# A change to a kernel

A Trainium2 kernel in raw Bass. Each change is traced through the code before it is run; then its result is given, and at the end why.

## The inputs

From the reference program:

~~~python
kernel_name = 'mk_prb_d1_jaxref_r8_bd78e9'
~~~

The reference program's inputs, by name, type and shape:

~~~text
L0_attn_x: float32 [4, 512, 256]
L0_attn_Wq: float32 [256, 256]
L0_attn_Wk: float32 [64, 256]
L0_attn_Wv: float32 [64, 256]
L0_attn_memory: float32 [64, 64]
L0_attn_memory_norm: float32 [64, 1]
L0_attn_memory_weight: float32 [1]
L0_ffn_router_w: float32 [256, 8]
L0_ffn_w1: float32 [8, 256, 1024]
L0_ffn_w2: float32 [8, 512, 256]
L0_ffn_w_gate: float32 [256, 1024]
L0_ffn_w_up: float32 [256, 1024]
L0_ffn_w_down: float32 [1024, 256]
~~~

## The kernel

This version passes the check below. Parts that the changes do not touch are left out, as marked.

~~~python
from contextlib import ExitStack
import numpy as np
import concourse.bass as bass
from concourse import mybir
F32 = mybir.dt.float32
BF16 = mybir.dt.bfloat16
F32R = mybir.dt.float32r
I32 = mybir.dt.int32
U32 = mybir.dt.uint32
ALU = mybir.AluOpType
ACT = mybir.ActivationFunctionType
X_AXIS = mybir.AxisListType.X
P = 128
def wait(eng, sem, value):
    if isinstance(value, int) and value <= 0:
        return
    eng.wait_ge(sem, value)
def build(nc, x, wqT, wkT, wvT, memory, memory_norm, memory_weight, router_w, w1, w2, w_gate, w_up, w_down, out):
    BATCH, SEQ, D = x.shape
    T = BATCH * SEQ
    NT = T // P
    KD = D // P
    DKV = wkT.shape[1]
    DH = 8
    H = DKV // DH
    G = D // DKV
    ST = SEQ // P
    STEPS = BATCH * H
    E, _, F2 = w1.shape
    F = F2 // 2
    FS = w_gate.shape[1]
    TOPK = 2
    TILES = (T * TOPK + E * (P - 1)) // P
    SLOTS = TILES * P
# ... lines 35 to 44 left out
    assert (D, DKV, H, G, ST, E, F, FS, TILES) == (256, 64, 8, 4, 4, 8, 512, 1024, 39)
    q_stacks = nc.dram_tensor("q_stacks", [G, H, R, T], BF16, kind="Internal").ap()
    k_stacks = nc.dram_tensor("k_stacks", [H, R, T], BF16, kind="Internal").ap()
    slot_x = nc.dram_tensor("slot_x", [SLOTS, D], F32, kind="Internal").ap()
    slot_y = nc.dram_tensor("slot_y", [SLOTS, D], F32, kind="Internal").ap()
    x_rows = x.rearrange("b s d -> (b s) d")
    out_rows = out.rearrange("b s d -> (b s) d")
    with ExitStack() as ctx:
        def sb(name, shape, dt=F32):
            return ctx.enter_context(nc.sbuf_tensor(name, shape, dt))
        def sem(name):
            return ctx.enter_context(nc.semaphore(name))
        ps = ctx.enter_context(nc.psum_tensor("ps", [P, 8, 512], F32))
        acc = sb("acc", [P, NT, D])
        xn = sb("xn", [P, NT, D])
        xnT = sb("xnT", [P, KD, T])
# ... lines 61 to 66 stand in the diff
        logits = sb("logits", [P, NT, E])
        router = sb("router", [P, KD, 32])
        v_head = sb("v_head", [P, 2, ST, 32])
        ident = sb("ident", [P, P])
        before = sb("before", [P, P], BF16)
        ones = sb("ones", [P, 512], BF16)
        zeros = sb("zeros", [P, D])
# ... lines 74 to 83 left out
        iota_e = sb("iota_e", [P, E])
        iota_t = sb("iota_t", [P, TILES])
        full_at = sb("full_at", [P, NT])
        onehot = sb("onehot", [P, TOPK * NT, E], BF16)
        tiles_e = sb("tiles_e", [P, E])
        cum_a = sb("cum_a", [P, E])
        cum_b = sb("cum_b", [P, E])
        slot_f = sb("slot_f", [P, TOPK * NT])
        slot = sb("slot", [P, TOPK * NT], U32)
        expert_f = sb("expert_f", [P, TILES])
        expert = sb("expert", [P, TILES], I32)
# ... lines 95 to 102 left out
        e_x = sb("e_x", [P, 2, D])
        rank, total, run_a, run_b = [big[:, 22288 + 256 * n:22544 + 256 * n].rearrange("p (w e) -> p w e", e=E)
                                     for n in range(4)]
        gt = big[:, 23312:23440].rearrange("p (e c) -> p e c", e=E)
        le = big[:, 23440:23440 + TILES * E].rearrange("p (j e) -> p j e", e=E)
        qf = big[:, 0:4096].rearrange("p (m t) -> p m t", m=KD)
        qr = big[:, 4096:8192].rearrange("p (m t) -> p m t", m=KD)
        qc = [big[:, 8192 + 2048 * n:8192 + 2048 * (n + 1)].bitcast(BF16).rearrange("p (m t) -> p m t", m=KD)
# ... lines 111 to 114 left out
        qe = big[:, 14336:18432].rearrange("p (m t) -> p m t", m=KD)
        kc = [big[0:DKV, 18432 + 1024 * n:18432 + 1024 * (n + 1)].bitcast(BF16) for n in range(3)]
        wq_sb = big[:, 21504:22016].rearrange("p (k n) -> p k n", k=KD)
        wkv_sb = big[:, 22016:22272].rearrange("p (k n) -> p k n", k=KD)
        mtmp = big[:, 4096:6144].rearrange("p (a d) -> p a d", a=8)
        w1_sb = big[:, 0:16384].rearrange("p (e k n) -> p e k n", e=E, k=KD)
# ... lines 121 to 143 stand in the diff
        e_y = xnf[:, 3584:4096].rearrange("p (a n) -> p a n", a=2)
        gath = xnf.rearrange("p (a w n) -> p a w n", a=2, w=8)
        x_loaded = [sem(f"x_loaded{n}") for n in range(4)]
# ... lines 147 to 182 left out
        experts_known = sem("experts_known")
# ... lines 184 to 191 left out
        ones_rows = sem("ones_rows")
# ... lines 193 to 202 left out
        scores_ready = sem("scores_ready")
# ... lines 204 to 210 left out
        o_ready = sem("o_ready")
        o_added = sem("o_added")
        w12_loaded = sem("w12_loaded")
# ... lines 214 to 219 stand in the diff
        hT_in_psum = sem("hT_in_psum")
        hT_ready = sem("hT_ready")
        y_in_psum = sem("y_in_psum")
        y_ready = sem("y_ready")
        y_stored = [sem(f"y_stored{n}") for n in range(2)]
        shw_loaded = sem("shw_loaded")
        gathered = [sem(f"gathered{a}") for a in range(2)]
        s_up = sem("s_up")
        s_silu = sem("s_silu")
        s_h = sem("s_h")
# ... lines 230 to 236 left out
        w_hi_ready = sem("w_hi_ready")
# ... lines 238 to 241 left out
        NF = FS // P
# ... lines 243 to 247 left out
        def live(j):
            return not isinstance(j, int) or 0 <= j < TILES
        def over_tiles(eng, tile):
            for j in range(4):
                tile(j, j // 2, j % 2)
            with eng.Fori(2, TILES // 2 - 1) as pair:
                for a in range(2):
                    tile(pair * 2 + a, pair, a)
            for j in range(TILES // 2 * 2 - 2, TILES + 2):
# ... lines 257 to 260 left out
        NLOOP = STEPS // 4
        PAIRS = STEPS // 2
        @block.sync
        def _(sp):
# ... lines 265 to 272 left out
            sp.dma_start(router[:, :, 0:E], router_w.rearrange("(k p) n -> p k n", p=P)).then_inc(proj_loaded, 16)
            sp.dma_start(wg_sb, w_gate.rearrange("(k p) n -> p k n", p=P)).then_inc(shw_loaded, 16)
            sp.dma_start(wu_sb, w_up.rearrange("(k p) n -> p k n", p=P)).then_inc(shw_loaded, 16)
            sp.dma_start(wd_sb, w_down.rearrange("(k p) n -> p k n", p=P)).then_inc(shw_loaded, 16)
# ... lines 277 to 279 left out
                sp.dma_start(mem_w[DKV * a:DKV * (a + 1), MEMW * a:MEMW * a + DKV], memory).then_inc(mem_loaded, 16)
                sp.dma_start(mem_w[DKV * a:DKV * (a + 1), MEMW * a + DKV:MEMW * (a + 1)], memory_norm)\
                  .then_inc(mem_loaded, 16)
            sp.wait_ge(consts_ready, 1)
            sp.dma_start(slot_x.rearrange("(j p) d -> p j d", p=P),
                         zeros[:, :].unsqueeze(1).to_broadcast([P, TILES, D])).then_inc(slots_cleared, 16)
            for n in range(4):
                for half in range(2):
                    sp.dma_start(k_st[n][HALF * half + R:HALF * half + RM, :], ones[0:3, :]).then_inc(ones_rows, 16)
            for part, done in ((0, part_hi), (1, part_mid), (2, part_lo)):
                sp.wait_ge(done, 1)
                for c in range(NC):
                    if K_PART[c] == part:
                        sp.dma_start(k_stacks[:, DH * c:DH * (c + 1), :], kc[part][:, :]).then_inc(stacks_written, 16)
            for part, done in ((0, part_hi), (1, part_mid), (2, part_lo)):
                for m in range(KD):
                    sp.wait_ge(done, 2 + m)
                    for c in range(NC):
                        if Q_PART[c] == part:
                            sp.dma_start(q_stacks[2 * m:2 * m + 2, :, DH * c:DH * (c + 1), :], qc[part][:, m, :])\
                              .then_inc(stacks_written, 16)
            sp.wait_ge(stacks_written, 16 * NC * (1 + KD))
            def load_stack(b, h, n):
                for half in range(2):
                    rows = slice(HALF * half, HALF * half + R)
                    sp.dma_start(q_st[n][rows, :, :],
                                 q_stacks.rearrange("(g two) h r t -> two g h r t", two=2)[
                                     half, :, bass.ds(h, 1), :, bass.ds(b * SEQ, SEQ)].rearrange("g o r t -> r (o g) t"))\
                      .then_inc(stack_loaded[n], 16)
                    sp.dma_start(k_st[n][rows, :],
                                 k_stacks[bass.ds(h, 1), :, bass.ds(b * SEQ, SEQ)].rearrange("o r t -> r (o t)"))\
# ... lines 311 to 316 left out
                        sp.dma_start(q_st[s % 4][row:row + 1, :, :].rearrange("o g s -> o (g s)"),
                                     m_parts[8 * half:8 * half + 8, s % 2, c, :]).then_inc(m_loaded[s % 2], 16)
            sp.wait_ge(s_hused, NF)
            load_stack(0, 0, 0)
            load_stack(0, 1, 1)
            sp.wait_ge(s_hused, 2 * NF)
            load_stack(0, 2, 2)
            def steps(b, h0, last):
                for s in range(4):
                    i = b * H + (h0 + s)
                    m_rows(i, s)
                    if last and s > 0:
                        continue
                    wait(sp, scores_ready, i * 16)
# ... lines 331 to 340 left out
            def load_x(j, a):
                wait(sp, exT_in_psum, j - 1)
                sp.dma_start(e_x[:, a, :], slot_x[bass.ds(j * P, P), :]).then_inc(ex_loaded[a], 16)
# ... lines 344 to 347 left out
            def store_y(j, a):
                sp.wait_ge(y_ready, j + 1)
                sp.dma_start(slot_y[bass.ds(j * P, P), :], e_y[:, a, :]).then_inc(y_stored[a], 16)
            def tile(j, pair, a):
                if live(j + 2):
                    load_x(j + 2, a)
                if live(j - 2):
# ... lines 355 to 367 left out
        def _(pool):
            count = [0]
            def link(ins):
                count[0] += 1
                ins.then_inc(pool_step, 1)
                pool.wait_ge(pool_step, count[0])
# ... lines 374 to 398 left out
            def stage_v(i, b, h, s):
                wait(pool, pv_done, ST * (i - 1))
                first = (DH + 1) * (s % 2)
                pool.tensor_copy(v_head[:, s % 2, :, first:first + DH],
                                 v_all[:, bass.ds(b * ST, ST), bass.ds(h * DH, DH)]).then_inc(v_head_ready, 1)
            def split_m(i, s, pairs):
                a = s % 2
                pool.wait_ge(negm_ready, i + 1)
                wait(pool, m_loaded[a], pairs * 96)
                pool.tensor_tensor(m_parts[:, a, 0, :], negm[:, a, :], zeros[0:16, 0:P], ALU.subtract).then_inc(m_hi, 1)
                pool.wait_ge(m_hi, i + 1)
                pool.tensor_tensor(negr[:, a, :], negm[:, a, :], m_parts[:, a, 0, :], ALU.subtract).then_inc(m_res, 1)
                pool.wait_ge(m_res, i + 1)
                pool.tensor_tensor(m_parts[:, a, 1, :], negr[:, a, :], zeros[0:16, 0:P], ALU.subtract).then_inc(m_mid, 1)
# ... lines 413 to 415 left out
            def add_o(pair, a, b, h):
                pool.wait_ge(o_ready, pair + 1)
                place = acc[:, bass.ds(b * ST, ST), :].rearrange("p t (g c) -> p t g c", g=G)[
# ... lines 419 to 425 left out
            for n in range(NT // 2):
                pool.wait_ge(mem_used, n + 1)
                place = acc[:, 2 * n:2 * n + 2, :]
# ... lines 429 to 452 left out
            for a in range(2):
                pool.wait_ge(y_stored[a], 16 * ((TILES + 1 - a) // 2))
            for n in range(NT // 4):
                wait(pool, s_mix, 8 * (n - 1))
                for c in range(4):
                    for k in range(TOPK):
                        w = k * NT + 4 * n + c
                        pool.indirect_dma_start(
                            out=gath[:, n % 2, 2 * c + k, :], out_offset=None, in_=slot_y,
                            in_offset=bass.IndirectOffsetOnAxis(ap=slot[:, w:w + 1], axis=0)).then_inc(gathered[n % 2], 16)
        @block.scalar
        def _(act):
# ... lines 465 to 471 left out
            def copy_qk(u):
                n, part = divmod(u, 3)
# ... lines 474 to 489 left out
            act.activation(o_sb[:, 0, :], ps[:, 1, :], ACT.Copy).then_inc(lT_copied, 1)
            for half, bank in enumerate((0, 3)):
                act.wait_ge(v_in_psum, half + 1)
                act.activation(v_all[:, 8 * half:8 * half + 8, :].rearrange("p c n -> p (c n)"), ps[:, bank, :],
                               ACT.Copy).then_inc(v_copied, 1)
            act.wait_ge(qk_copied, 12)
            act.activation(kc[0], kf, ACT.Copy).then_inc(part_hi, 1)
# ... lines 497 to 500 left out
            def silu_shared(n, f):
                act.wait_ge(s_up, n * (2 * NF) + (2 * f + 1))
                wait(act, s_h, n * NF + max(f - 1, 0))
                act.activation(silu_buf[n][:, f % 2, :], ps[:, f % 2 * (1 - n), :], ACT.Silu).then_inc(s_silu, 1)
            def q_hi(m):
                act.activation(qc[0][:, m, :], qf[:, m, :], ACT.Copy).then_inc(part_hi, 1)
            def k_mid():
                act.wait_ge(residual, 1)
                act.activation(kc[1], kr, ACT.Copy).then_inc(part_mid, 1)
            def q_mid(m):
                act.wait_ge(residual, 2 + m)
                act.activation(qc[1][:, m, :], qr[:, m, :], ACT.Copy).then_inc(part_mid, 1)
# ... lines 513 to 526 left out
            def negate_max(i, s):
                act.wait_ge(maxT_in_psum, i + 1)
                wait(act, m_ready, i - 1)
                act.activation(negm[:, s % 2, :], ps[0:16, RING[MAX_AT % 3], 0:P], ACT.Copy, scale=-1.0)\
                   .then_inc(negm_ready, 1)
            def evacuate_o(pair, a):
                act.wait_ge(pv_done, 2 * ST * (pair + 1))
                wait(act, oT_in_psum, pair - 1)
                act.activation(o_sb[:, a, :], ps[:, 6, :], ACT.Copy).then_inc(o_copied, 1)
            def copy_oT(pair, a):
                act.wait_ge(oT_in_psum, pair + 1)
                wait(act, o_ready, pair - 1)
                act.activation(oT_sb[:, a, :, :].rearrange("p (w two) n -> p w (two n)", two=2),
                               ps[:, RING[OUT_AT % 3], :].rearrange("p (w n) -> p w n", n=32)[:, :, 0:2 * (DH + 1)],
                               ACT.Copy).then_inc(oT_copied, 1)
# ... lines 542 to 549 stand in the diff
                    t, g = divmod(u, G)
                    if u == 4 and not last:
                        negate_max(i + 1, s + 1)
# ... lines 553 to 560 left out
                    act.wait_ge(scores_ready, i * 16 + (u + 1))
                    if g == 0:
                        wait(act, pv_done, i * ST + (t - 1))
                    act.activation(probs[:, t % 2, g, :], ps[:, RING[turn_of(u) % 3], :], ACT.Exp, scale=SCALE)\
                       .then_inc(probs_ready, 1)
            def load_expert(n):
                act.dma_start(w1_sb[:, n, :, :], w1[n].rearrange("(k p) n -> p k n", p=P)).then_inc(w12_loaded, 16)
                act.dma_start(w2_sb[:, n, :, :], w2[n].rearrange("(k p) n -> p k n", p=P)).then_inc(w12_loaded, 16)
            LATE = {-4: (4, 5), -3: (6,), -2: (7,), -1: ()}
            negate_max(0, 0)
            for i in range(4):
                exps(0, i, first=i == 0)
                if i == 0:
                    act.wait_ge(mem_added, NT // 2)
                    act.wait_ge(stacks_written, 16 * NC * (1 + KD))
# ... lines 576 to 579 left out
            for i in range(STEPS - 4, STEPS):
                for n in LATE[i - STEPS]:
                    load_expert(n)
                exps(NLOOP - 1, i % 4, last=i == STEPS - 1)
            copy_ex(1, 1)
            evacuate_o(PAIRS - 1, 1)
# ... lines 586 to 601 stand in the diff
                act.activation(e_silu[:, a, :], ps[:, 4 * a, :], ACT.Silu).then_inc(silu_done, 1)
            def copy_y(j, pair, a):
                act.wait_ge(y_in_psum, j + 1)
# ... lines 605 to 617 stand in the diff
                    copy_y(j - 2, pair - 1, a)
                if isinstance(j, int) and j == 3:
                    load_shared()
            over_tiles(act, tile)
            split_w(1)
# ... lines 623 to 629 stand in the diff
                    split_w(m + 2)
                act.wait_ge(s_h, FIRST + m + 1)
                wait(act, s_hused, FIRST + m - 2 if m > 2 else 0)
                act.activation(h_hi[m % 3], h_full[m % 3], ACT.Copy).then_inc(h_hi_ready, 1)
        @block.vector
        def _(dve):
            count = [0]
            def link(ins):
                count[0] += 1
                ins.then_inc(dve_step, 1)
                dve.wait_ge(dve_step, count[0])
            for n in range(4):
                tiles = range(4 * n, 4 * n + 4)
                part = slice(4 * n, 4 * n + 4)
# ... lines 644 to 650 left out
                dve.tensor_scalar_add(meanvar[:, part, 1], meanvar[:, part, 1], EPS).then_inc(var_ready, 1)
                dve.wait_ge(sd_ready, n + 1)
                link(dve.reciprocal(rstd[:, part], sd[:, part]))
                link(dve.tensor_tensor(sd[:, part], rstd[:, part], rstd[:, part], ALU.mult))
                link(dve.tensor_tensor(sd[:, part], sd[:, part], meanvar[:, part, 1], ALU.mult))
                link(dve.tensor_scalar(sd[:, part], sd[:, part], -0.5, 1.5, ALU.mult, ALU.add))
                link(dve.tensor_tensor(rstd[:, part], rstd[:, part], sd[:, part], ALU.mult))
                for c in tiles:
                    dve.tensor_scalar(xn[:, c, :], acc[:, c, :], meanvar[:, c, 0:1], rstd[:, c:c + 1],
                                      ALU.subtract, ALU.mult).then_inc(xn_ready, 1)
            dve.wait_ge(logits_in_psum, 1)
            dve.tensor_copy(logits[:, :, :].rearrange("p (g t) e -> p g t e", g=4),
                            ps[:, 2, :].rearrange("p (t g e) -> p g t e", t=4, g=4)[:, :, :, 0:E])\
# ... lines 664 to 671 left out
            dve.tensor_tensor(score[:, 1, :], top[:, :, 1], top[:, :, 0], ALU.subtract).then_inc(gap_ready, 1)
# ... lines 673 to 675 left out
            dve.tensor_tensor(onehot[:, :, :],
                              choice[:, :, :].rearrange("p k c -> p (k c)").unsqueeze(2).to_broadcast([P, W, E]),
                              iota_e[:, :].unsqueeze(1).to_broadcast([P, W, E]), ALU.is_equal)\
               .then_inc(onehot_ready, 1)
            def res(n, f, r, c):
                dve.wait_ge(part_hi, n)
                dve.tensor_tensor(r, f, c, ALU.subtract).then_inc(residual, 1)
            def low(n, r, c, out_part):
                dve.wait_ge(part_mid, n)
                dve.wait_ge(residual, n)
                dve.tensor_tensor(out_part, r, c, ALU.subtract).then_inc(part_lo, 1)
# ... lines 687 to 712 left out
            def count_tiles():
# ... lines 714 to 727 left out
                dve.tensor_scalar_min(expert[:, :], expert_f[:, :], float(E - 1)).then_inc(experts_known, 1)
# ... lines 729 to 746 left out
            def shared_h(n, f):
                dve.wait_ge(s_silu, n * NF + (f + 1))
                dve.wait_ge(s_up, n * (2 * NF) + (2 * f + 2))
                wait(dve, s_hused, n * NF + max(f - 1, 0))
                dve.tensor_tensor(h_buf[n][:, f % 2, :], silu_buf[n][:, f % 2, :],
                                  ps[:, 1 if n == 1 else 2 + f % 2, :], ALU.mult).then_inc(s_h, 1)
            def row_of(c):
                return acc[:, bass.ds(c, 1), :].rearrange("p o d -> p (o d)")
            def add_shared(n):
                dve.wait_ge(s_hused, n * NF + NF)
                for c in range(4):
                    row = row_of(n * 4 + c)
                    dve.tensor_tensor(row, row, ps[:, 4 + c, 0:D], ALU.add).then_inc(s_add, 1)
            def maxima(i, s, v, bank):
                dve.wait_ge(a_ready, i * 8 + (v + 1))
                if v == 0:
                    wait(dve, maxT_in_psum, i - 1)
# ... lines 764 to 795 left out
            for n in range(NT // 2):
# ... lines 797 to 799 left out
                wait(dve, mem_added, n - 3)
                for a in range(2):
                    last = dve.scalar_tensor_tensor(
                        mtmp[:, 2 * (n % 4) + a, :].rearrange("p (g n) -> p g n", g=G), read[:, a, :, 0:DKV],
# ... lines 804 to 809 stand in the diff
                o = oT_sb[:, a, :, :]
                dve.reciprocal(rden[:, a, :], o[:, :, DH]).then_inc(rden_ready, 1)
                dve.wait_ge(rden_ready, pair + 1)
                dve.scalar_tensor_tensor(otmp[:, a, :, :], o[:, :, 0:DH], mixw[:, 3:4],
                                         rden[:, a, :].unsqueeze(2).to_broadcast([P, 32, DH]), ALU.mult, ALU.mult)\
                   .then_inc(o_ready, 1)
            def step(blk, s, first=False, ahead=True):
                i = blk * 4 + s
                for v in range(8):
                    if v == 7 and s % 2 == 0 and not first:
                        finish_o(blk * 2 + (s // 2 - 1), (s // 2 + 1) % 2)
                    if ahead:
                        maxima(i + 2, s, v, 2 * (v % 2))
            for i in range(4):
                step(0, i, first=i == 0)
            with dve.Fori(1, NLOOP - 1) as blk:
                for s in range(4):
# ... lines 827 to 833 stand in the diff
                dve.tensor_copy(e_hT[:, a, :, :].rearrange("p k n -> p (k n)"), ps[:, 3, :]).then_inc(hT_ready, 1)
            def make_h(j, a):
                dve.wait_ge(silu_done, j + 1)
                dve.wait_ge(up_done, j * 2 + 2)
# ... lines 838 to 857 stand in the diff
            def mix(batch, k):
                half = batch % 2
                dve.wait_ge(gathered[half], (batch // 2 + 1) * (16 * 8))
                dve.wait_ge(s_add, 4 * max(batch, 2))
                for c in range(4):
# ... lines 863 to 865 left out
                    dve.scalar_tensor_tensor(row, gath[:, half, 2 * c + k, :],
                                             score[:, k, batch * 4 + c:batch * 4 + c + 1], row,
                                             ALU.mult, ALU.add).then_inc(s_mix, 1)
# ... lines 869 to 871 left out
            low_w(1)
            for m in range(LAST):
# ... lines 874 to 880 stand in the diff
                dve.tensor_tensor(h_lo[m % 3], h_full[m % 3], h_hi[m % 3], ALU.subtract).then_inc(h_lo_ready, 1)
                if m + 2 < NF:
# ... lines 883 to 890 left out
        def _(pe):
            pe.wait_ge(ident_ready, 1)
            def transpose_xn(g):
                for c in range(4):
                    pe.wait_ge(xn_ready, 4 * g + c + 1)
                    for m in range(KD):
# ... lines 897 to 903 left out
            def project_qk(u):
                n, part = divmod(u, 3)
                pe.wait_ge(xT_copied, 2 * n + 2)
                wait(pe, qk_copied, u - 3)
                for k in range(KD):
                    tokens = xnT[:, k, 512 * n:512 * (n + 1)]
                    if part == 0:
                        last = pe.matmul(ps[:, 4 + u % 4, :], wkv_sb[:, k, :], tokens,
                                         start=k == 0, stop=k == KD - 1)
                    else:
                        last = pe.matmul(ps[:, 4 + u % 4, :], wq_sb[:, k, P * (part - 1):P * part], tokens,
                                         start=k == 0, stop=k == KD - 1)
# ... lines 916 to 922 left out
            for k in range(KD):
                for g in range(4):
                    last = pe.matmul(ps[32 * g:32 * (g + 1), 1, :], router[:, k, :], xnT[:, k, 512 * g:512 * (g + 1)],
                                     start=k == 0, stop=k == KD - 1)
# ... lines 927 to 934 left out
            for t in range(4):
                last = pe.transpose(ps[:, 2, P * t:P * (t + 1)], o_sb[:, 0, P * t:P * (t + 1)], ident[:, :])
            last.then_inc(logits_in_psum, 1)
            def shared_down(n, f, tiles=()):
                pe.wait_ge(s_h, n * NF + (f + 1))
                if f == 0:
                    wait(pe, s_add, n * 4)
# ... lines 942 to 958 left out
            def scores_for_max(i, s, blk, v, hidden=False):
                if v == 0:
                    pe.wait_ge(stack_loaded[s], blk * 64 + 64)
                if hidden:
                    bank = 2
                    wait(pe, max_done, i * 8 + v)
                else:
# ... lines 966 to 968 left out
                    wait(pe, max_done, i * 8 + (v - 1))
# ... lines 970 to 975 left out
            def shared_group(n):
                for f in range(NF):
                    tiles = HIDDEN.get(f, ()) if n == 1 else ()
                    if n == 0:
                        wait(pe, s_h, max(f - 1, 0))
                        banks = f % 2, 2 + f % 2
                    else:
                        pe.wait_ge(s_h, n * NF + f)
# ... lines 984 to 990 left out
            pe.wait_ge(shw_loaded, 48)
# ... lines 992 to 996 left out
            pe.wait_ge(s_h, NF)
            W = TOPK * NT
            flags = onehot[:, :, :].rearrange("p w e -> p (w e)")
            pe.matmul(ps[:, 3, 0:W * E], before[:, :], flags, start=True, stop=True)
            pe.matmul(ps[:, 3, W * E:2 * W * E], ones[:, 0:P], flags, start=True, stop=True)\
              .then_inc(ranks_in_psum, 1)
            shared_group(1)
            def bank_free(i, turn, outputs=0):
# ... lines 1005 to 1007 left out
                if back == MAX_AT:
                    wait(pe, negm_ready, i + 2)
                elif back == OUT_AT:
                    wait(pe, oT_copied, outputs)
                else:
                    v = back - (back > MAX_AT) - (back > OUT_AT)
                    wait(pe, probs_ready, i * 16 + (v + 1))
# ... lines 1015 to 1021 left out
            pe.wait_ge(sigma_ready, KD)
            pe.wait_ge(s_h, 2 * NF)
            for c in range(NT):
# ... lines 1025 to 1029 left out
                wait(pe, mem_used, c // 2 - 1)
                for m in range(KD):
# ... lines 1032 to 1036 left out
            def transpose_o(pair, a):
                pe.wait_ge(o_copied, pair + 1)
                if isinstance(pair, int) and pair == PAIRS - 1:
                    pe.wait_ge(probs_ready, STEPS * 16)
                else:
                    bank_free(pair * 2 + 2, OUT_AT)
                for st in range(ST):
                    last = pe.transpose(ps[:, RING[OUT_AT % 3], P * st:P * (st + 1)],
                                        o_sb[:, a, P * st:P * (st + 1)], ident[:, :])
                last.then_inc(oT_in_psum, 1)
            def weighted_values(i, s, t, pair=0):
                pe.wait_ge(probs_ready, i * 16 + 4 * (t + 1))
                if t == 0:
                    pe.wait_ge(v_head_ready, i + 1)
                    if s % 2 == 0:
                        wait(pe, o_copied, pair)
                for g in range(G):
                    last = pe.matmul(ps[32 * g:32 * (g + 1), 6, :], v_head[:, s % 2, t, :], probs[:, t % 2, g, :],
                                     start=s % 2 == 0 and t == 0, stop=s % 2 == 1 and t == ST - 1)
# ... lines 1056 to 1073 stand in the diff
                pair = blk * 2 + s // 2
                pe.wait_ge(m_loaded[s % 2], blk * 192 + 96 * (s // 2 + 1))
                for t in range(ST):
                    for g in range(PAIR):
# ... lines 1078 to 1081 left out
                        for half in range(2):
                            rows = slice(HALF * half, HALF * half + RM)
                            pe.matmul(ps[:, RING[turn_of(2 * v + half) % 3], :], k_st[s][rows, P * t:P * (t + 1)],
                                      q_st[s][rows, g, :], start=True, stop=True).then_inc(scores_ready, 1)
                        if ahead:
# ... lines 1087 to 1095 left out
                    if last and t == 0:
                        pe.wait_ge(experts_known, 1)
# ... lines 1098 to 1104 stand in the diff
                step(0, i, first=i == 0)
            with pe.Fori(1, NLOOP - 1) as blk:
                for s in range(4):
                    step(blk, s)
            for i in range(STEPS - 4, STEPS):
                step(NLOOP - 1, i % 4, ahead=i + 2 < STEPS, last=i == STEPS - 1)
            weighted_values(STEPS - 1, STEPS - 1, ST - 1)
            def transpose_h(j, a):
                pe.wait_ge(h_ready, j + 1)
                wait(pe, hT_ready, j)
                for k in range(F // P):
                    last = pe.transpose(ps[:, 3, P * k:P * (k + 1)], e_h[:, a, P * k:P * (k + 1)], ident[:, :])
                last.then_inc(hT_in_psum, 1)
            def down(j, a):
                e = pe.value_load(expert[0:1, bass.ds(j, 1)], min_val=0, max_val=E - 1)
                pe.wait_ge(hT_ready, j + 1)
                wait(pe, y_ready, j - 1)
                for k in range(F // P):
                    w = w2_sb[:, bass.ds(e, 1), k, :].rearrange("p o n -> p (o n)")
                    last = pe.matmul(ps[:, 6 + a, 0:D], e_hT[:, a, k, :], w, start=k == 0, stop=k == F // P - 1)
                last.then_inc(y_in_psum, 1)
            def tile(j, pair, a):
                if live(j) and not (isinstance(j, int) and j == 0):
                    up(j, a)
                if live(j - 1):
                    transpose_h(j - 1, 1 - a)
                if live(j + 1) and not (isinstance(j, int) and j == 0):
                    transpose_x(j + 1, pair + a, 1 - a)
                if live(j - 2):
                    down(j - 2, a)
            pe.wait_ge(probs_ready, 16 * STEPS)
# ... lines 1136 to 1138 left out
            def split_up(m):
                n, f = m // NF, m % NF
                tokens = slice(512 * n, 512 * (n + 1))
                wait(pe, s_h, FIRST + m - 1 if m > 1 else 0)
                for w in range(2):
                    for count, (weights, xs, w_sem, x_sem) in enumerate((
                            (w_hi[f], x_hi, w_hi_ready, x_hi_ready), (w_hi[f], x_lo, w_hi_ready, x_lo_ready),
                            (w_lo[f], x_hi, w_lo_ready, x_hi_ready))):
                        pe.wait_ge(w_sem, f + 1)
                        pe.wait_ge(x_sem, n + 1)
                        for k in range(KD):
                            part = P * (KD * w + k)
                            last = pe.matmul(ps[:, 2 * w + m % 2, :], weights[:, part:part + P], xs[:, k, tokens],
                                             start=count == 0 and k == 0, stop=count == 2 and k == KD - 1)
                    last.then_inc(s_up, 1)
            def split_down(m):
                f = m % NF
                pe.wait_ge(h_lo_ready, m + 1)
                if m == 0:
                    pe.wait_ge(y_ready, TILES)
                if f == 0:
                    pe.wait_ge(s_add, 4 * (2 + m // NF))
                for c in range(4):
                    part = slice(P * c, P * (c + 1))
# ... lines 1163 to 1191 left out
~~~

## The check

Each version is built for the chip and then run in the instruction-level simulator with its race detector on. The run must end, and the outputs must be finite and agree with the reference within bounds. A version can fail by a data race, a semaphore race, a deadlock, NaN or inf, wrong values, a read of memory that it has not written, or a refusal by the build. The simulator fills memory that was never written with NaN and refuses most reads of bytes that still belong to an earlier tile.

## Change 1, to the kernel above

~~~diff
--- before.py
+++ after.py
@@ -61,6 +61,8 @@
         with nc.sbuf_tensor("split", [P, 24576], F32R) as split:
             pass
         big = sb("big", [P, 24576])
+        with nc.sbuf_tensor("att_r", [P, 9216], F32R) as att_r:
+            pass
         att = sb("att", [P, 9216])
         o_sb = sb("o_sb", [P, 2, 512])
         v_all = sb("v_all", [P, NT, DKV])
@@ -121,23 +123,31 @@
         w2_sb = big[:, 16384:24576].rearrange("p (e k n) -> p e k n", e=E, k=F // P)
         probs = att[:, 0:4096].rearrange("p (a g s) -> p a g s", a=2, g=G)
         q_st = [att[:, c:c + 512].bitcast(BF16).rearrange("p (g s) -> p g s", g=PAIR)
-                for c in (6144, 6656, 7168, 7680)]
-        k_st = [att[:, 8192 + 256 * n:8448 + 256 * n].bitcast(BF16) for n in range(4)]
+                for c in (6144, 6656, 7168, 4096)]
+        k_st = [att[:, c:c + 256].bitcast(BF16) for c in (7680, 7936, 8192, 4608)]
         wg_sb = att[:, 0:2048].rearrange("p (k n) -> p k n", k=KD)
         wu_sb = att[:, 2048:4096].rearrange("p (k n) -> p k n", k=KD)
         wd_sb = att[:, 4096:6144].rearrange("p (k n) -> p k n", k=FS // P)
         sh_silu = att[:, 6144:7168].rearrange("p (a n) -> p a n", a=2)
+        late_silu = att[:, 0:1024].rearrange("p (a n) -> p a n", a=2)
         sh_h = att[:, 7168:8192].rearrange("p (a n) -> p a n", a=2)
         silu_buf = [sh_silu, xnT[:, :, 0:512]]
         h_buf = [sh_h, o_sb]
-        w_gu = att[:, 0:4096].rearrange("p (w n) -> p w n", w=2 * KD)
+        wg_late = att[:, 6912:8960].rearrange("p (k n) -> p k n", k=KD)
+        wu_late = xnT[:, :, 0:FS]
+        wd_late = [v_all[:, 4 * f:4 * f + 4, :].rearrange("p c n -> p (c n)") for f in range(4)] + \
+                  [o_sb[:, f // 2, D * (f % 2):D * (f % 2 + 1)] for f in range(4)]
         w_hi, w_lo = [[split[:, 1536 * f + 768 * n:1536 * f + 768 * (n + 1)] for f in range(FS // P)] for n in range(2)]
         x_hi, x_lo = [split[:, 12288 + 2048 * n:14336 + 2048 * n].rearrange("p (k n) -> p k n", k=KD) for n in range(2)]
         h_hi, h_lo = [[split[:, 16384 + 1536 * a + 512 * n:16896 + 1536 * a + 512 * n] for n in range(3)]
                       for a in range(2)]
-        h_full = [att[:, 7168 + 512 * n:7680 + 512 * n] for n in range(3)]
+        h_full = [att[:, 1024 + 512 * n:1536 + 512 * n] for n in range(3)]
         xnf = xn[:, :, :].rearrange("p c d -> p (c d)")
-        e_xT = xnf[:, 0:512].rearrange("p (a k n) -> p a k n", a=2, k=KD)
+        e_xT0 = xnf[:, 0:256].rearrange("p (k n) -> p k n", k=KD)
+        e_w_hi, e_w_lo = [[att_r[:, c:c + KD * F2].rearrange("p (k n) -> p k n", k=KD) for c in cs]
+                          for cs in ((0, 4864), (2048, 6912))]
+        e_x_hi, e_x_lo = [[att_r[:, c:c + D].rearrange("p (k n) -> p k n", k=KD) for c in cs]
+                          for cs in ((4096, 4352), (4608, 8960))]
         e_silu = xnf[:, 512:1536].rearrange("p (a n) -> p a n", a=2)
         e_h = xnf[:, 1536:2560].rearrange("p (a n) -> p a n", a=2)
         e_hT = xnf[:, 2560:3584].rearrange("p (a k n) -> p a k n", a=2, k=F // P)
@@ -214,6 +224,9 @@
         ex_loaded = [sem(f"ex_loaded{n}") for n in range(2)]
         exT_in_psum = sem("exT_in_psum")
         exT_ready = sem("exT_ready")
+        ex_lo_ready = sem("ex_lo_ready")
+        ew_hi_ready = sem("ew_hi_ready")
+        ew_lo_ready = sem("ew_lo_ready")
         up_done = sem("up_done")
         silu_done = sem("silu_done")
         h_ready = sem("h_ready")
@@ -542,8 +555,15 @@
             def copy_ex(j, a):
                 act.wait_ge(exT_in_psum, j + 1)
                 wait(act, up_done, (j - 1) * 2)
-                act.activation(e_xT[:, a, :, :], ps[:, 2, 0:D].rearrange("p (k n) -> p k n", k=KD), ACT.Copy)\
+                place = e_xT0 if isinstance(j, int) and j == 0 else e_x_hi[a]
+                act.activation(place, ps[:, 2, 0:D].rearrange("p (k n) -> p k n", k=KD), ACT.Copy)\
                    .then_inc(exT_ready, 1)
+            def round_w1(j, a):
+                e = act.value_load(expert[0:1, bass.ds(j, 1)], min_val=0, max_val=E - 1)
+                wait(act, up_done, (j - 1) * 2)
+                for k in range(KD):
+                    act.activation(e_w_hi[a][:, k, :], w1_sb[:, bass.ds(e, 1), k, :].rearrange("p o n -> p (o n)"),
+                                   ACT.Copy).then_inc(ew_hi_ready, 1)
             def exps(blk, s, first=False, last=False):
                 i = blk * 4 + s
                 for u in range(16):
@@ -586,16 +606,23 @@
             copy_oT(PAIRS - 1, 1)
             def load_shared():
                 act.wait_ge(pv_done, ST * STEPS)
-                act.dma_start(wg_sb, w_gate.rearrange("(k p) n -> p k n", p=P)).then_inc(shw_loaded, 16)
-                act.dma_start(wu_sb, w_up.rearrange("(k p) n -> p k n", p=P)).then_inc(shw_loaded, 16)
-                act.dma_start(wd_sb, w_down.rearrange("(k p) n -> p k n", p=P)).then_inc(shw_loaded, 16)
+                act.dma_start(wu_late, w_up.rearrange("(k p) n -> p k n", p=P)).then_inc(shw_loaded, 16)
+                act.dma_start(v_all[:, :, :].rearrange("p (f c) n -> p f (c n)", f=4),
+                              w_down[0:4 * P, :].rearrange("(f p) n -> p f n", p=P)).then_inc(shw_loaded, 16)
+                act.dma_start(o_sb[:, :, :].rearrange("p a (f n) -> p (a f) n", n=D),
+                              w_down[4 * P:8 * P, :].rearrange("(f p) n -> p f n", p=P)).then_inc(shw_loaded, 16)
+            def load_gate():
+                act.wait_ge(up_done, 2 * (TILES - 1))
+                act.dma_start(wg_late, w_gate.rearrange("(k p) n -> p k n", p=P)).then_inc(shw_loaded, 16)
             def split_x(n):
                 act.activation(x_hi[:, :, 512 * n:512 * (n + 1)], xnT[:, :, 512 * (n + 2):512 * (n + 3)], ACT.Copy)\
                    .then_inc(x_hi_ready, 1)
             def split_w(f):
-                act.activation(w_hi[f][:, 0:512].rearrange("p (w n) -> p w n", w=2 * KD),
-                               w_gu[:, :, P * f:P * (f + 1)], ACT.Copy)
-                act.activation(w_hi[f][:, 512:768], wd_sb[:, f, :], ACT.Copy).then_inc(w_hi_ready, 1)
+                act.activation(w_hi[f][:, 0:256].rearrange("p (k n) -> p k n", k=KD),
+                               wg_late[:, :, P * f:P * (f + 1)], ACT.Copy)
+                act.activation(w_hi[f][:, 256:512].rearrange("p (k n) -> p k n", k=KD),
+                               wu_late[:, :, P * f:P * (f + 1)], ACT.Copy)
+                act.activation(w_hi[f][:, 512:768], wd_late[f], ACT.Copy).then_inc(w_hi_ready, 1)
             def silu_g(j, a):
                 act.wait_ge(up_done, j * 2 + 1)
                 wait(act, h_ready, j - 1)
@@ -605,13 +632,17 @@
                 wait(act, y_stored[a], pair * 16)
                 act.activation(e_y[:, a, :], ps[:, 6 + a, 0:D], ACT.Copy).then_inc(y_ready, 1)
             def tile(j, pair, a):
+                if live(j + 1) and not (isinstance(j, int) and j == 0):
+                    round_w1(j + 1, 1 - a)
                 if live(j):
                     silu_g(j, a)
+                if isinstance(j, int) and j == TILES - 1:
+                    load_gate()
                 if live(j + 1) and not (isinstance(j, int) and j == 0):
                     copy_ex(j + 1, 1 - a)
                 if isinstance(j, int) and j == TILES + 1:
                     act.wait_ge(y_in_psum, TILES)
-                    act.wait_ge(shw_loaded, 96)
+                    act.wait_ge(shw_loaded, 112)
                     split_x(0)
                     split_w(0)
                 if live(j - 2):
@@ -623,7 +654,7 @@
             for m in range(LAST):
                 act.wait_ge(s_up, 2 * (FIRST + m) + 1)
                 act.wait_ge(s_h, FIRST + max(m - 1, 0))
-                act.activation(sh_silu[:, m % 2, :], ps[:, m % 2, :], ACT.Silu).then_inc(s_silu, 1)
+                act.activation(late_silu[:, m % 2, :], ps[:, m % 2, :], ACT.Silu).then_inc(s_silu, 1)
                 if m == 2:
                     split_x(1)
                 if m + 2 < NF:
@@ -804,6 +835,17 @@
                         mixw[:, 2:3], mden[:, n % 2, a, :].unsqueeze(2).to_broadcast([P, G, DKV]),
                         ALU.mult, ALU.mult)
                 last.then_inc(mem_used, 1)
+            def rest_w1(j, a, k):
+                e = dve.value_load(expert[0:1, bass.ds(j, 1)], min_val=0, max_val=E - 1)
+                w = w1_sb[:, bass.ds(e, 1), k, :].rearrange("p o n -> p (o n)")
+                if isinstance(j, int) and j == 1:
+                    dve.tensor_copy(e_w_hi[a][:, k, :], w).then_inc(ew_hi_ready, 1)
+                dve.wait_ge(ew_hi_ready, (j - 1) * 2 + (k + 1))
+                dve.tensor_tensor(e_w_lo[a][:, k, :], w, e_w_hi[a][:, k, :], ALU.subtract).then_inc(ew_lo_ready, 1)
+            def rest_x(j, a):
+                dve.wait_ge(exT_ready, j + 1)
+                dve.tensor_tensor(e_x_lo[a], ps[:, 2, 0:D].rearrange("p (k n) -> p k n", k=KD), e_x_hi[a],
+                                  ALU.subtract).then_inc(ex_lo_ready, 1)
             def finish_o(pair, a):
                 dve.wait_ge(oT_copied, pair + 1)
                 wait(dve, o_added, pair - 1)
@@ -827,7 +869,13 @@
                     step(blk, s)
             for i in range(STEPS - 4, STEPS):
                 step(NLOOP - 1, i % 4, ahead=i + 2 < STEPS)
+            dve.wait_ge(experts_known, 1)
+            dve.wait_ge(w12_loaded, 16 * 2 * E)
+            dve.wait_ge(scores_ready, 16 * (STEPS - 1) + 1)
+            for k in range(KD):
+                rest_w1(1, 1, k)
             finish_o(PAIRS - 1, 1)
+            rest_x(1, 1)
             def copy_hT(j, a):
                 dve.wait_ge(hT_in_psum, j + 1)
                 wait(dve, y_in_psum, j - 1)
@@ -838,20 +886,27 @@
                 wait(dve, hT_in_psum, j - 1)
                 dve.tensor_tensor(e_h[:, a, :], e_silu[:, a, :], ps[:, 4 * a + 1, :], ALU.mult).then_inc(h_ready, 1)
             def tile(j, pair, a):
+                ahead = live(j + 1) and not (isinstance(j, int) and j == 0)
+                if ahead:
+                    for k in range(KD):
+                        rest_w1(j + 1, 1 - a, k)
+                if live(j):
+                    make_h(j, a)
+                if ahead:
+                    rest_x(j + 1, 1 - a)
                 if live(j - 1):
                     copy_hT(j - 1, 1 - a)
-                if live(j):
-                    make_h(j, a)
             def low_x(n):
                 dve.wait_ge(x_hi_ready, n + 1)
                 dve.tensor_tensor(x_lo[:, :, 512 * n:512 * (n + 1)], xnT[:, :, 512 * (n + 2):512 * (n + 3)],
                                   x_hi[:, :, 512 * n:512 * (n + 1)], ALU.subtract).then_inc(x_lo_ready, 1)
             def low_w(f):
                 dve.wait_ge(w_hi_ready, f + 1)
-                dve.tensor_tensor(w_lo[f][:, 0:512].rearrange("p (w n) -> p w n", w=2 * KD),
-                                  w_gu[:, :, P * f:P * (f + 1)],
-                                  w_hi[f][:, 0:512].rearrange("p (w n) -> p w n", w=2 * KD), ALU.subtract)
-                dve.tensor_tensor(w_lo[f][:, 512:768], wd_sb[:, f, :], w_hi[f][:, 512:768], ALU.subtract)\
+                for part, w in ((0, wg_late), (256, wu_late)):
+                    dve.tensor_tensor(w_lo[f][:, part:part + 256].rearrange("p (k n) -> p k n", k=KD),
+                                      w[:, :, P * f:P * (f + 1)],
+                                      w_hi[f][:, part:part + 256].rearrange("p (k n) -> p k n", k=KD), ALU.subtract)
+                dve.tensor_tensor(w_lo[f][:, 512:768], wd_late[f], w_hi[f][:, 512:768], ALU.subtract)\
                    .then_inc(w_lo_ready, 1)
             over_tiles(dve, tile)
             dve.wait_ge(o_added, PAIRS)
@@ -874,7 +929,7 @@
                 dve.wait_ge(s_silu, FIRST + m + 1)
                 dve.wait_ge(s_up, 2 * (FIRST + m) + 2)
                 wait(dve, s_hused, FIRST + m - 2 if m > 2 else 0)
-                dve.tensor_tensor(h_full[m % 3], sh_silu[:, m % 2, :], ps[:, 2 + m % 2, :], ALU.mult).then_inc(s_h, 1)
+                dve.tensor_tensor(h_full[m % 3], late_silu[:, m % 2, :], ps[:, 2 + m % 2, :], ALU.mult).then_inc(s_h, 1)
                 if m == 2:
                     low_x(1)
                 dve.wait_ge(h_hi_ready, m + 1)
@@ -1056,18 +1111,29 @@
                 last.then_inc(pv_done, 1)
             def transpose_x(j, pair, a):
                 pe.wait_ge(ex_loaded[a], pair * 16 + 16)
-                wait(pe, exT_ready, j)
+                if isinstance(j, int) and j == 1:
+                    pe.wait_ge(exT_ready, 1)
+                else:
+                    wait(pe, ex_lo_ready, j - 1)
                 for k in range(KD):
                     last = pe.transpose(ps[:, 2, P * k:P * (k + 1)], e_x[:, a, P * k:P * (k + 1)], ident[:, :])
                 last.then_inc(exT_in_psum, 1)
-            def up(j, a, halves=(0, 1)):
-                e = pe.value_load(expert[0:1, bass.ds(j, 1)], min_val=0, max_val=E - 1)
-                pe.wait_ge(exT_ready, j + 1)
+            def up_first(n):
+                e = pe.value_load(expert[0:1, 0:1], min_val=0, max_val=E - 1)
+                pe.wait_ge(exT_ready, 1)
+                for k in range(KD):
+                    w = w1_sb[:, bass.ds(e, 1), k, F * n:F * (n + 1)].rearrange("p o n -> p (o n)")
+                    last = pe.matmul(ps[:, n, :], e_xT0[:, k, :], w, start=k == 0, stop=k == KD - 1)
+                last.then_inc(up_done, 1)
+            def up(j, a):
+                pe.wait_ge(ex_lo_ready, j)
+                pe.wait_ge(ew_lo_ready, j * 2)
                 wait(pe, h_ready, j - 1)
-                for n in halves:
-                    for k in range(KD):
-                        w = w1_sb[:, bass.ds(e, 1), k, F * n:F * (n + 1)].rearrange("p o n -> p (o n)")
-                        last = pe.matmul(ps[:, 4 * a + n, :], e_xT[:, a, k, :], w, start=k == 0, stop=k == KD - 1)
+                for n in range(2):
+                    for count, (xs, ws) in enumerate(((e_x_hi, e_w_hi), (e_x_lo, e_w_hi), (e_x_hi, e_w_lo))):
+                        for k in range(KD):
+                            last = pe.matmul(ps[:, 4 * a + n, :], xs[a][:, k, :], ws[a][:, k, F * n:F * (n + 1)],
+                                             start=count == 0 and k == 0, stop=count == 2 and k == KD - 1)
                     last.then_inc(up_done, 1)
             def step(blk, s, first=False, ahead=True, last=False):
                 i = blk * 4 + s
@@ -1098,7 +1164,7 @@
                         pe.wait_ge(w12_loaded, 16 * 2 * E)
                         transpose_x(0, 0, 0)
                     if last and t in (1, 2):
-                        up(0, 0, (t - 1,))
+                        up_first(t - 1)
                     if last and t == 3:
                         transpose_x(1, 0, 1)
             for i in range(4):
~~~

### Trace

**Step 1. The hunks in order.**
- Layout 1: `att_r`, an F32R name for the bytes that `att` then takes.
- Layout 2: `q_st` to columns 6144, 6656, 7168, 4096; `k_st` to 7680, 7936, 8192, 4608. New: `late_silu`, `wg_late`, `wu_late`, `wd_late`, `e_w_hi/lo`, `e_x_hi/lo`, `e_xT0`; `h_full` to 1024.
- Semaphores `ex_lo_ready`, `ew_hi_ready`, `ew_lo_ready`.
- Scalar: `copy_ex` target, `round_w1`, `load_shared` split with `load_gate`, `split_w` sources, threshold 112, `late_silu`.
- Vector: `rest_w1`, `rest_x`, a prologue for tile 1, tile order, `low_w`, `late_silu`.
- Tensor: `transpose_x` wait, `up_first`, three-term `up`. The sync queue's code is in no hunk.

**Step 2. Map of `att` in columns (9216).** Early shared phase: `wg_sb` 0:2048, `wu_sb` 2048:4096, `wd_sb` 4096:6144, `sh_silu` 6144:7168, `sh_h` 7168:8192. The attention phase now has `probs` 0:4096, `q_st[3]` 4096:4608, `k_st[3]` 4608:4864, `q_st[0..2]` 6144:7680, `k_st[0..2]` 7680:8448. Before the change `k_st` was 8192:9216, outside every early shared buffer. Now `k_st[3]` lies in `wd_sb` (its k = 2 block, 4608:4864 exactly), and `k_st[0]` and `k_st[1]` lie in `sh_h`. Who writes `k_st` during the early phase?

**Step 3. The early write.** The sync program issues `sp.dma_start(wd_sb, w_down...).then_inc(shw_loaded, 16)`, then the memory loads, then `sp.wait_ge(consts_ready, 1)`, then `slot_x`, then for n in 0..3 and both halves `sp.dma_start(k_st[n][HALF * half + R:HALF * half + RM, :], ones[0:3, :]).then_inc(ones_rows, 16)`. For n = 3 that writes three partitions per half, columns 4608:4864. `wd_sb` covers all 128 partitions of those columns. Does a wait order the two DMAs? The printed wait between them is on `consts_ready`, named for the constants and not incremented by the `w_down` DMA; no printed line there waits on `shw_loaded`. Lines 277 to 279 are left out. Being on one queue does not order the writes of two DMAs: the Trainium skill's DMA page says a later DMA may complete its writes before an earlier one, and that only the full completion count gives order. So two writes to the same bytes are unordered.

**Step 4. The readers of those bytes.** The tensor queue does `pe.wait_ge(shw_loaded, 48)` and then runs `shared_group(0)`, whose down product uses `wd_sb`. 48 is the three weight DMAs; `ones_rows` is not in it. Whether some left-out line waits on `ones_rows` before this is not visible, but even such a wait would leave the write pair of step 3 unordered. If ones land last, three rows per half of the `w_down` block are ones pairs, and group 0 and 1 sums are wrong; if the weights land last, `k_st[3]` loses its ones.

**Step 5. `k_st[0]` and `k_st[1]` against `sh_h`.** `shared_h(0, f)` writes `h_buf[0][:, f % 2, :]`; f = 1 gives 7680:8192 on 128 partitions, all of `k_st[0]` and `k_st[1]`. Later `load_stack` restores only `rows = slice(HALF * half, HALF * half + R)`, so the rows R to RM keep products of the shared expert. `scores` multiplies `k_st[s][rows, ...]` with RM rows, so the maximum's parts would be weighted by these bits instead of by ones. Wrong values on every schedule in which the products land last, which is the natural one.

**Step 6. The stack loads.** `load_stack(0, 0, 0)` and `load_stack(0, 1, 1)` follow `sp.wait_ge(s_hused, NF)`: group 0 is then through with `sh_silu` and `sh_h`, since group 1 uses `xnT` and `o_sb`. `k_st[2]` at 8192:8448 is outside the early buffers. `load_stack(0, 2, 2)` waits for 2·NF. The load of step 3's stack comes inside `steps`, later still. These close.

**Step 7. Tile 1 weights early on the vector queue.** `e_w_hi[1]` 4864:6912 and `e_w_lo[1]` 6912:8960 cover the stacks of s = 0, 1, 2. `dve.wait_ge(scores_ready, 16 * (STEPS - 1) + 1)` passes after the last step's first score; matmuls complete in program order, so steps up to STEPS − 2 are done reading. The last step's stack, 4096:4864, is untouched. `w12_loaded` and `experts_known` are waited for.

**Step 8. `ew_hi_ready` with two incrementers.** The vector queue gives 1 and 2 for tile 1. The scalar queue gives 3 and 4 for tile 2, after `wait(act, up_done, 2)`, met by `up_first(0)` and `up_first(1)`. Does anything on the scalar queue before that need the vector queue's two copies? `copy_ex(1, 1)`, `copy_oT` and `silu_g(0, 0)` do not wait on `ew_hi_ready` or `ew_lo_ready`. So `dve.wait_ge(ew_hi_ready, 2)` could be met by a scalar increment: a second possible fault, a semaphore one, far later in the run.

**Step 9. Late shared weights.** Counts: 48 early, then three in `load_shared` and one in `load_gate`, 48 + 64 = 112, which matches. `load_gate` writes 6912:8960, `e_w_lo[1]`; its last reader is `up(37, 1)`, and `up_done` ≥ 76 covers tile 37. `late_silu` and `h_full` at 0:2560 cover `e_w_hi[0]` and part of `e_w_lo[0]`, read last by `up(38, 0)`, which the `y_in_psum` ≥ TILES wait covers. `wu_late` is `xnT` 0:1024, while `x_hi` is taken from 1024 on.

**Step 10. PSUM bank 2 in the tile loop.** `rest_x` reads bank 2 after `exT_ready` ≥ j + 1, which follows the scalar read, so the two engines do not overlap. The next `transpose_x(j)` waits for `ex_lo_ready` ≥ j − 1, for j = 2 the value 1 that `rest_x(1, 1)` gives. Closed.

**Step 11. Weighing.** The DMA of `wd_sb` and the ones DMA into `k_st[3]` write the same bytes with no completion wait between them in any printed line, and both are issued near the start of the kernel. That comes before the overwritten ones rows of step 5 show as values and before the semaphore doubt of step 8. The forecast is a data race at the start, with wrong values behind it.

Verdict before the run: it fails with a data race (chance of passing: 3 in 100).

### Result

The version failed with a data race.

~~~text
RaceCondition: Single-core race (core 0)
WRITE(att) without proper synchronization with prior op WRITE(att) that updates shw_loaded to 48, but this WRITE only waited on shw_loaded >= 0. Both are SDMA packets (numbered per (queue, engine) ring, over the whole run, in the order their producers registered them): prior is packets on HWDGE queue of SP (qSPDynamicHW) engines 0,1,2,3,4,5,6,7,8,9,10,11,12,13,14,15 (#10 on engine 0); current is packets on HWDGE queue of SP (qSPDynamicHW) engines 0,1,2 (#23 on engine 0): the two DMAs spray these bytes over their engines differently (or the simulator does not know which engine moves which byte  [cut]
Prior Instruction I-63 :  SP DMACopy out=[dt.float32@att_set+4096:[[9216, 128], [256, 8], [1, 256]]] in=[dt.float32@w_down_set:[[256, 128], [32768, 8], [1, 256]]] queue=qSPDynamicHW mode=Copy oob_is_err=True cce_op=AluOpType.bypass single_packet=False ant_dge_precooked=True  update:S[shw_loaded]+=16
Current Instruction I-78 :  SP DMACopy out=[dt.bfloat16@att_set+893952:[[18432, 3], [1, 512]]] in=[dt.bfloat16@ones_set:[[512, 3], [1, 512]]] queue=qSPDynamicHW mode=Copy oob_is_err=True cce_op=AluOpType.bypass single_packet=False ant_dge_precooked=False  update:S[ones_rows]+=16
~~~

## Trying a fix

Step 3 found it: I-63 loads wd_sb; I-78 puts ones at 893952 = 97·9216, so partition 97, column 0 in I-78's 2-byte view is k_st[3]'s 4608. Restoring k_st to 8192:9216 also cures step 5; step 8's ew_hi_ready needs a scalar wait. The message is cut.

~~~diff
--- before.py
+++ after.py
@@ -125,5 +125,5 @@
         q_st = [att[:, c:c + 512].bitcast(BF16).rearrange("p (g s) -> p g s", g=PAIR)
                 for c in (6144, 6656, 7168, 4096)]
-        k_st = [att[:, c:c + 256].bitcast(BF16) for c in (7680, 7936, 8192, 4608)]
+        k_st = [att[:, 8192 + 256 * n:8448 + 256 * n].bitcast(BF16) for n in range(4)]
         wg_sb = att[:, 0:2048].rearrange("p (k n) -> p k n", k=KD)
         wu_sb = att[:, 2048:4096].rearrange("p (k n) -> p k n", k=KD)
@@ -560,4 +560,5 @@
                    .then_inc(exT_ready, 1)
             def round_w1(j, a):
+                act.wait_ge(ew_hi_ready, (j - 1) * 2)
                 e = act.value_load(expert[0:1, bass.ds(j, 1)], min_val=0, max_val=E - 1)
                 wait(act, up_done, (j - 1) * 2)
~~~

Columns 8192:9216 lie outside every early shared buffer. Tile 1's weights end at 8960, so they touch only the first three k_st, already read; e_x_lo[1] takes k_st[3] after the last scores through exT_ready. The scalar wait for 2 puts increments 3 and 4 behind the vector queue's two, and the vector prologue needs no later scalar work. Left-out lines and an unseen fault in the new three-term product remain the risk; passing is likely. Chance of passing: 82 in 100.

The patched version passed the check.

The run confirms the patched version under this check, not on a chip. The `k_st` edit removes the reported overlap, the scalar wait adds an order, and all of the change but its `k_st` move is kept. Neither edit was run alone, so the pass does not show whether the scalar wait was needed; it gives up rounding tile 2's weights before the vector queue's copies for tile 1. The cause's "partition 97, column 0" is false: 893952 = 48·18432 + 9216, so partition 48, 2-byte column 9216, float column 4608.

## Why change 1 failed

The deciding rule is from the Trainium skill's DMA page: one queue does not order the writes of two DMAs, and only the full completion count does. Before the change `k_st` lay at 8192:9216, clear of the early weights, and that protected the same DMA lines.

The semaphore doubt has its own rule. An increment that a wait did not count, but could be met by, must be ordered after that wait or after the increments it counted; the scalar queue's 3 and 4 had neither order. No run showed this fault.

A chip could be harmed by the first fault: whichever write lands last, either `w_down` rows or the ones are lost. The sizes of the errors were not run.

The trace in hindsight. The forecast was right. Step 3 decided it, on top of step 2's map, and named the same two DMAs as the message. The message settles step 3's doubt about left-out lines: the wait on `shw_loaded` was 0.

Step 4's left-out wait on `ones_rows` stays open and does not matter to this pair.

Step 5's overlap of `sh_h` (7680:8192) with `k_st[0]` and `k_st[1]` is sound by the printed columns, but the failing run did not reach a verdict on it. The patched version lacks it, with `k_st` at 8192:9216.

For step 8, the patched version keeps both incrementers of `ew_hi_ready` on one semaphore and puts the scalar queue's increments behind a wait for the vector queue's two.

To carry over. When a buffer is moved within a shared region, list every write to it, constant rows written once at the start included. Check what orders each new overlapping pair. Where the earlier access is a DMA's write, a wait for its full completion count does; being on one queue does not order a later DMA's read or write after it.
